# A change to a kernel

A Trainium2 kernel in Tile for eight cores. Each change is traced through the code before it is run; then its result is given, and at the end why.

## The inputs

From the reference program:

~~~python
kernel_name = 'mk_flamingo_gated_d1_seqx_r8_948102'
~~~

The reference program's inputs, by name, type and shape, before any split over the cores:

~~~text
x: bfloat16 [16, 256, 128]
ctx_1024: bfloat16 [16, 1601, 128]
g_xattn: bfloat16 [1]
g_ffn: bfloat16 [1]
L0_xattn_Wq: bfloat16 [16, 128, 8]
L0_xattn_Wk: bfloat16 [16, 128, 8]
L0_xattn_Wv: bfloat16 [16, 128, 8]
L0_xattn_Wo: bfloat16 [128, 128]
L0_ffn_router_w: bfloat16 [8, 128]
L0_ffn_w1: bfloat16 [8, 512, 128]
L0_ffn_b1: bfloat16 [8, 512]
L0_ffn_w2: bfloat16 [8, 128, 512]
L0_ffn_b2: bfloat16 [8, 128]
~~~

## The kernel

This version passes the check below.

~~~python
import concourse.bass as bass
import concourse.tile as tile
from concourse import mybir
from concourse.masks import make_identity
F32 = mybir.dt.float32
BF = mybir.dt.bfloat16
I32 = mybir.dt.int32
U32 = mybir.dt.uint32
A = mybir.AluOpType
AF = mybir.ActivationFunctionType
AX = mybir.AxisListType
M = 1601
MT = 12
LIMIT = 72.0
def input_shard_spec():
    c = ("core_a", "core_b", "hbm")
    return {
        "x": (c, None, None),
        "ctx_1024": (c, None, None),
        "L0_ffn_w1": (c, None, None),
        "L0_ffn_b1": (c, None),
        "L0_ffn_w2": (c, None, None),
    }
def kernel(tc, ins, outs):
    nc = tc.nc
    x, ctx, out = ins["x"], ins["ctx_1024"], outs[0]
    from contextlib import ExitStack
    with ExitStack() as es:
        P = es.enter_context(tc.sbuf_pool(name="const", bufs=1))
        W = es.enter_context(tc.sbuf_pool(name="work", bufs=2))
        H = es.enter_context(tc.sbuf_pool(name="hid", bufs=4))
        PP = es.enter_context(tc.sbuf_pool(name="probs", bufs=5))
        PS = es.enter_context(tc.psum_pool(name="ps", bufs=2))
        PO = es.enter_context(tc.psum_pool(name="po", bufs=1))
        def S_tile(dt=F32):
            return PS.tile([128, 3, 512 if dt == F32 else 1024], dt, name="S", tag="S")
        def m_tile(dt=F32):
            return PO.tile([128, 512 if dt == F32 else 1024], dt, name="m", tag="m")
        xs = P.tile([128, 4, 128], BF, name="xs")
        wn = P.tile([48, 128, 8], BF, name="wn")
        cs = [P.tile([128, MT, 128], BF, name=f"cs{b}") for b in range(2)]
        ctl = [P.tile([65, 128], BF, name=f"ctl{b}") for b in range(2)]
        def ctx_view(b):
            return ctx[b, 0:1536, :].rearrange("(p t) d -> p t d", t=MT)
        xv = x.rearrange("b (p i) d -> p b i d", p=128)
        xsv = xs[:].rearrange("p (b i) d -> p b i d", b=2)
        nc.sync.dma_start(out=xsv, in_=xv)
        nc.scalar.dma_start(out=wn[0:16], in_=ins["L0_xattn_Wk"][:, :, :])
        nc.sync.dma_start(out=wn[16:32], in_=ins["L0_xattn_Wq"][:, :, :])
        nc.scalar.dma_start(out=wn[32:48], in_=ins["L0_xattn_Wv"][:, :, :])
        nc.sync.dma_start(out=cs[0][:, 0:4, :], in_=ctx_view(0)[:, 0:4, :])
        nc.sync.dma_start(out=cs[0][:, 4:8, :], in_=ctx_view(0)[:, 4:8, :])
        nc.sync.dma_start(out=cs[0][:, 8:12, :], in_=ctx_view(0)[:, 8:12, :])
        nc.sync.dma_start(out=ctl[0][:], in_=ctx[0, 1536:1601, :])
        nc.sync.dma_start(out=cs[1][:], in_=ctx_view(1))
        nc.sync.dma_start(out=ctl[1][:], in_=ctx[1, 1536:1601, :])
        won = P.tile([128, 128], BF, name="won")
        nc.sync.dma_start(out=won[:], in_=ins["L0_xattn_Wo"][:, :])
        rwn = P.tile([8, 128], BF, name="rwn")
        nc.sync.dma_start(out=rwn[:], in_=ins["L0_ffn_router_w"][:, :])
        b1n = P.tile([4, 128], BF, name="b1n")
        nc.sync.dma_start(out=b1n[:], in_=ins["L0_ffn_b1"].rearrange("e (t p) -> (e t) p", p=128))
        b2n = P.tile([8, 128], BF, name="b2n")
        nc.sync.dma_start(out=b2n[:], in_=ins["L0_ffn_b2"][:, :])
        gg = P.tile([128, 2], BF, name="gg")
        nc.sync.dma_start(out=gg[:, 0:1], in_=ins["g_xattn"][None, :].to_broadcast((128, 1)))
        nc.sync.dma_start(out=gg[:, 1:2], in_=ins["g_ffn"][None, :].to_broadcast((128, 1)))
        w1n = P.tile([128, 4, 128], BF, name="w1n")
        nc.sync.dma_start(out=w1n[:], in_=ins["L0_ffn_w1"].rearrange("e (t p) c -> p (e t) c", p=128))
        w2n = P.tile([128, 512], BF, name="w2n")
        nc.sync.dma_start(out=w2n[:], in_=ins["L0_ffn_w2"][0])
        EARLY = {mybir.EngineType.PE, mybir.EngineType.Activation, mybir.EngineType.DVE, mybir.EngineType.Pool}
        startup = tc.manual_schedule(engines=EARLY)
        startup.__enter__()
        VF = [P.tile([128, MT, 16, 9], BF, name=f"VF{b}") for b in range(2)]
        for b in range(2):
            nc.vector.memset(VF[b][:, :, :, 8], 1.0)
        ident = P.tile([128, 128], BF, name="ident")
        make_identity(nc, ident[:])
        epsc = P.tile([128, 4], F32, name="epsc")
        nc.gpsimd.memset(epsc[:], -0.5)
        m16 = P.tile([128, 16], BF, name="m16")
        nc.gpsimd.memset(m16[:], 1.0)
        nc.gpsimd.affine_select(m16[:], m16[:], compare_op=A.is_ge, fill=0.0, base=0, pattern=[[-8, 16]], channel_multiplier=1)
        nc.gpsimd.affine_select(m16[:], m16[:], compare_op=A.is_ge, fill=0.0, base=7, pattern=[[8, 16]], channel_multiplier=-1)
        m4 = P.tile([128, 4], BF, name="m4")
        with nc.allow_low_precision(reason="0/1 sums"):
            nc.vector.tensor_reduce(m4[:], m16[:].rearrange("p (r h) -> p h r", r=4), AX.X, A.add)
        m4f = P.tile([128, 4], F32, name="m4f")
        nc.vector.tensor_copy(m4f[:], m4[:])
        ec = P.tile([128, 8], F32, name="ec")
        im = P.tile([64, 16], BF, name="im")
        on16 = P.tile([16, 128], BF, name="on16")
        it8 = P.tile([128, 8], F32, name="it8")
        tg = P.tile([128, 2], F32, name="tg")
        VA = [P.tile([128, 16, 9], BF, name=f"VA{b}") for b in range(2)]
        VB = [P.tile([128, 16, 9], BF, name=f"VB{b}") for b in range(2)]
        Vl = P.tile([64, 16, 9], BF, name="Vl")
        kl = [P.tile([128, 32], BF, name=f"kl{b}") for b in range(2)]
        def late_constants():
            for b in range(2):
                nc.gpsimd.memset(VA[b][:], 0.0)
                nc.gpsimd.memset(VB[b][:], 0.0)
                nc.gpsimd.memset(VA[b][0:64, :, 8], 1.0)
                nc.gpsimd.memset(VB[b][64:128, :, 8], 1.0)
                nc.gpsimd.memset(kl[b][:], 0.0)
            nc.gpsimd.tensor_copy(im[0:32, :], ident[0:32, 0:16])
            nc.gpsimd.tensor_copy(im[32:64, :], ident[32:64, 32:48])
            nc.gpsimd.tensor_copy(Vl[:, :, 8], im[:])
            nc.gpsimd.memset(ec[:], 2.718281828459045)
            nc.gpsimd.memset(on16[:], 1.0)
            nc.gpsimd.iota(it8[:], pattern=[[1, 8]], base=0, channel_multiplier=0, allow_small_or_imprecise_dtypes=True)
        wt = P.tile([128, 3, 16, 8], BF, name="wt")
        wps = PO.tile([128, 1024], BF, name="wps", tag="O")
        for e in range(8):
            nc.tensor.transpose(wps[:, e * 48 : (e + 1) * 48], wn[:, :, e], ident[0:48, 0:48])
        def wcopy(i):
            nc.vector.tensor_copy(
                wt[:, i], wps[:, 0:384].rearrange("p (e w h) -> p w h e", e=8, w=3)[:, i]
            )
        wk, wq, wv = (wt[:, i].rearrange("p h e -> p (h e)") for i in range(3))
        def layernorm(src, dst, n):
            st = W.tile([128, n, 6], F32, name="st", tag="st")
            mv = W.tile([128, n, 2], F32, name="mv", tag="mv")
            rs = W.tile([128, n], F32, name="rs", tag="rs")
            for i in range(n):
                nc.vector.bn_stats(st[:, i], src[:, i])
            for i in range(n):
                nc.vector.bn_aggr(mv[:, i], st[:, i])
            nc.gpsimd.tensor_scalar(rs[:], mv[:, :, 1], 1e-5, 0.0, A.add, A.add)
            nc.gpsimd.tensor_tensor(rs[:], rs[:], epsc[:, 0:n], A.pow)
            def norm():
                for i in range(n):
                    nc.vector.tensor_scalar(dst[:, i], src[:, i], mv[:, i, 0:1], rs[:, i : i + 1], A.subtract, A.mult)
            return norm
        xn = P.tile([128, 4, 128], BF, name="xn")
        xnT = P.tile([128, 512], BF, name="xnT")
        qT = P.tile([128, 512], BF, name="qT")
        qb = [P.tile([128, 4, 128], BF, name=f"qb{u}") for u in range(4)]
        def q_mm(u, n, t):
            nc.tensor.matmul(t[:, 0 : 128 * n], lhsT=wq, rhs=xnT[:, 128 * u : 128 * (u + n)], start=True, stop=True)
        def q_proj(u, n):
            norm = layernorm(xs[:, u : u + n], xn[:, u : u + n], n)
            yield -2
            norm()
            yield 1
            t = m_tile(BF)
            for i in range(n):
                nc.tensor.transpose(t[:, i * 128 : (i + 1) * 128], xn[:, u + i], ident[:])
            s = slice(128 * u, 128 * (u + n))
            nc.vector.tensor_copy(xnT[:, s], t[:, 0 : 128 * n])
            yield 1
            t = m_tile(F32)
            q_mm(u, n, t)
            nc.vector.tensor_copy(qT[:, s], t[:, 0 : 128 * n])
            for i in range(u, u + n):
                nc.vector.tensor_tensor(
                    qb[i][:],
                    qT[:, 128 * i : 128 * i + 128].unsqueeze(1).to_broadcast((128, 4, 128)),
                    m4[:].unsqueeze(2).to_broadcast((128, 4, 128)),
                    A.mult,
                )
            yield 1
        ctxT = [P.tile([128, M], BF, name=f"ctxT{b}") for b in range(2)]
        kT = [P.tile([128, M], BF, name=f"kT{b}") for b in range(2)]
        def v_mm(b, t0, n, t):
            for i in range(n):
                nc.tensor.matmul(
                    t[:, i * 128 : (i + 1) * 128], lhsT=ctxT[b][:, 128 * (t0 + i) : 128 * (t0 + i + 1)], rhs=wv,
                    start=True, stop=True, skip_group_check=True,
                )
            nc.vector.tensor_copy(
                VF[b][:, t0 : t0 + n, :, 0:8].rearrange("p t h e -> p (t h) e"),
                t[:, 0 : n * 128].rearrange("p (g e) -> p g e", e=8),
            )
        def kv_chunk(b, t0, n):
            t = m_tile(BF)
            s = slice(128 * t0, 128 * (t0 + n))
            for i in range(n):
                nc.tensor.transpose(t[:, i * 128 : (i + 1) * 128], cs[b][:, t0 + i], ident[:])
            nc.vector.tensor_copy(ctxT[b][:, s], t[:, 0 : 128 * n])
            yield 1
            t = m_tile(F32)
            nc.tensor.matmul(t[:, 0 : 128 * n], lhsT=wk, rhs=ctxT[b][:, s], start=True, stop=True)
            nc.vector.tensor_copy(kT[b][:, s], t[:, 0 : 128 * n])
            yield 1
            v_mm(b, t0, n, m_tile(F32))
            yield 1
        def kv_tails():
            two = range(2)
            t = m_tile(BF)
            for b in two:
                nc.tensor.transpose(t[:, 128 * b : 128 * b + 65], ctl[b][:], ident[0:65, 0:65])
            for b in two:
                nc.vector.tensor_copy(ctxT[b][:, 1536:1601], t[:, 128 * b : 128 * b + 65])
            yield 1
            t = m_tile(F32)
            for b in two:
                nc.tensor.matmul(
                    t[:, 128 * b : 128 * b + 65], lhsT=wk, rhs=ctxT[b][:, 1536:1601], start=True, stop=True,
                    skip_group_check=True,
                )
            for b in two:
                nc.vector.tensor_copy(kT[b][:, 1536:1601], t[:, 128 * b : 128 * b + 65])
                nc.vector.tensor_tensor(
                    kl[b][:, 0:16], m16[:], kT[b][:, 1600:1601].to_broadcast((128, 16)), A.mult
                )
            yield 1
            t = m_tile(F32)
            for b in two:
                for o in (0, 64):
                    nc.tensor.matmul(
                        t[o : o + 64, 128 * b : 128 * b + 128], lhsT=ctxT[b][:, 1536:1600], rhs=wv,
                        start=True, stop=True, skip_group_check=True,
                    )
            for b in two:
                for V, o in ((VA, 0), (VB, 64)):
                    nc.vector.tensor_copy(
                        V[b][o : o + 64, :, 0:8],
                        t[o : o + 64, 128 * b : 128 * b + 128].rearrange("p (h e) -> p h e", h=16),
                    )
            yield 1
            cr = [W.tile([128, 32], BF, name="cr", tag="cr") for b in two]
            for b in two:
                nc.vector.tensor_copy(cr[b][:], ctxT[b][:, 1600:1601].to_broadcast((128, 32)))
            t = m_tile(F32)
            for b in two:
                nc.tensor.matmul(t[32 * b : 32 * b + 32, 0:128], lhsT=cr[b][:], rhs=wv, start=True, stop=True)
            nc.vector.tensor_tensor(
                Vl[:, :, 0:8],
                t[0:64, 0:128].rearrange("p (h e) -> p h e", h=16),
                im[:].unsqueeze(2).to_broadcast((64, 16, 8)),
                A.mult,
            )
            yield 1
        ring = dict(replica_groups=[list(range(8))], sems=1)
        woT = P.tile([128, 128], BF, name="woT")
        rwT = P.tile([128, 8], BF, name="rwT")
        wme = P.tile([128, 8, 128], BF, name="wme")
        wall = P.tile([128, 8, 1024], BF, name="wall")
        bd = P.tile([128, 4], F32, name="bd")
        def small_weights():
            nc.scalar.activation(tg[:], gg[:], AF.Tanh)
            t = m_tile(BF)
            nc.tensor.transpose(t[:, 0:128], won[:], ident[:])
            nc.tensor.transpose(t[:, 128:136], rwn[:], ident[0:8, 0:8])
            nc.tensor.transpose(t[:, 136:140], b1n[:], ident[0:4, 0:4])
            nc.vector.tensor_copy(woT[:], t[:, 0:128])
            nc.vector.tensor_copy(rwT[:], t[:, 128:136])
            nc.vector.tensor_copy(bd[:], t[:, 136:140])
            yield 1
        def ffn_weights():
            sw = P.tile([128, 4], F32, name="sw")
            nc.vector.tensor_reduce(sw[:], w1n[:], AX.X, A.add)
            nc.gpsimd.tensor_tensor(sw[:], bd[:], sw[:], A.subtract)
            nc.gpsimd.tensor_scalar(sw[:], sw[:], 1.0 / 128, 0.0, A.mult, A.add)
            nc.gpsimd.tensor_tensor(w1n[:], w1n[:], sw[:].unsqueeze(2).to_broadcast((128, 4, 128)), A.add)
            yield -1
            for k, src in ((4, w2n[:]), (0, w1n[:].rearrange("p t c -> p (t c)"))):
                t = m_tile(BF)
                for i in range(4):
                    nc.tensor.transpose(t[:, i * 128 : (i + 1) * 128], src[:, i * 128 : (i + 1) * 128], ident[:])
                nc.vector.tensor_copy(wme[:, k : k + 4].rearrange("p t c -> p (t c)"), t[:, 0:512])
                if k:
                    yield 2
            wmf = wme[:].rearrange("p t c -> p (t c)")
            with tc.collective(shared_outs=[wall[:]], **ring) as cc:
                (recv,) = cc.sems
                cc.remote_dma_broadcast_einops(wall[:], wmf, remote_sem=recv, repeat="R p f -> S p R f")
                cc.wait_inc(recv, 16, acquire=[wall[:]])
            yield 1
        flag = P.tile([1, 1], I32, name="flag")
        mlast = P.tile([128, 2], BF, name="mlast")
        def bound():
            mx = P.tile([128, 3], F32, name="bmx")
            sq = P.tile([128, 2, M], BF, name="bsq")
            sqq = P.tile([128, 512], BF, name="bsqq")
            m32 = P.tile([128, 32], BF, name="m32")
            nc.gpsimd.memset(m32[:], 0.0)
            nc.gpsimd.tensor_copy(m32[:, 0:16], m16[:])
            def one(s, n, col):
                t = m_tile(F32)
                for c in range(4):
                    nc.tensor.matmul(
                        t[32 * c : 32 * c + 32, 0:n], lhsT=m32[:], rhs=s[:, c * n : c * n + n], start=True, stop=True,
                        skip_group_check=True,
                    )
                nc.vector.tensor_reduce(mx[:, col : col + 1], t[:, 0:n], AX.X, A.max)
            nc.gpsimd.tensor_tensor(sqq[:], qT[:], qT[:], A.mult)
            for b in range(2):
                nc.gpsimd.tensor_tensor(sq[:, b], kT[b][:], kT[b][:], A.mult)
            yield 3
            one(sqq, 128, 0)
            yield 1
            for b in range(2):
                one(sq[:, b], 400, 1 + b)
                nc.vector.tensor_copy(mlast[:, b : b + 1], sq[:, b, 1600:1601])
                yield 2
            km = P.tile([32, 4, 3], F32, name="bkm")
            for c in range(4):
                nc.vector.tensor_copy(km[:, c], mx[32 * c : 32 * c + 32, :])
            t = m_tile(F32)
            nc.tensor.matmul(t[0:32, 0:2], lhsT=m32[:], rhs=mlast[:], start=True, stop=True)
            kk = P.tile([32, 4], F32, name="bkk")
            nc.vector.tensor_reduce(kk[:, 0:1], km[:, :, 0], AX.X, A.max)
            nc.vector.tensor_reduce(kk[:, 1:2], km[:, :, 1:3], AX.XY, A.max)
            nc.vector.tensor_reduce(kk[:, 2:3], t[0:32, 0:2], AX.X, A.max)
            nc.vector.tensor_tensor(kk[:, 1:2], kk[:, 1:2], kk[:, 2:3], A.max)
            nc.vector.tensor_tensor(kk[:, 3:4], kk[:, 0:1], kk[:, 1:2], A.mult)
            ok = P.tile([32, 1], BF, name="bok")
            on32 = P.tile([32, 128], BF, name="on32")
            nc.gpsimd.memset(on32[:], 1.0)
            nc.vector.tensor_scalar(ok[:, 0:1], kk[:, 3:4], (8.0 * LIMIT) ** 2, None, A.is_le)
            yield 3
            t = m_tile(F32)
            nc.tensor.matmul(t[:, 0:1], lhsT=on32[:], rhs=ok[:], start=True, stop=True)
            mine = P.tile([128, 1], F32, name="flagme")
            theirs = P.tile([128, 8, 1], F32, name="flagall")
            nc.vector.tensor_scalar(mine[:], t[:, 0:1], 32.0, None, A.is_lt)
            with tc.collective(shared_outs=[theirs[:]], **ring) as cc:
                (recv,) = cc.sems
                cc.remote_dma_broadcast_einops(theirs[:], mine[:], remote_sem=recv, repeat="R p f -> S p R f")
                cc.wait_inc(recv, 16, acquire=[theirs[:]])
            nc.vector.tensor_reduce(flag[:], theirs[0:1].rearrange("p r f -> p (r f)"), AX.X, A.max)
            yield 1
        Osb = P.tile([128, 4, 16, 9], F32, name="Osb")
        def bank_list():
            L = []
            for b in range(2):
                ua, ub = 2 * b, 2 * b + 1
                full = lambda u: [("f", u, kt, rg) for kt in range(MT) for rg in range(4)]
                tail = [("t", b, None, rg) for rg in range(4)]
                L += full(ua) + tail + full(ub)
            return L
        def attention(nm=None, first=None):
            st = {}
            L = bank_list()
            groups = [L[i : i + 3] for i in range(0, len(L), 3)]
            left = {u: 12 * 4 + 5 for u in range(4)}
            p1 = P.tile([64, 256], BF, name="p1", tag="p1")
            tails = {}
            Sg = {}
            def scores(g):
                S = S_tile()
                Sg[g] = S
                for j, (k, u, kt, rg) in enumerate(groups[g]):
                    r = slice(32 * rg, 32 * rg + 32)
                    if k == "f":
                        parts = [(u, 0, 128, kT[u // 2][r, kt * 128 : (kt + 1) * 128])]
                    else:
                        parts = [(2 * u + i, 64 * i, 64, kT[u][r, 1536:1600]) for i in range(2)]
                    for uu, o, n, lhs in parts:
                        nc.tensor.matmul(
                            S[o : o + n, j, :], lhsT=lhs, rhs=qb[uu][r].rearrange("p h q -> p (h q)"),
                            start=True, stop=nm is None, skip_group_check=nm is not None,
                        )
                        if nm is not None:
                            nc.tensor.matmul(
                                S[o : o + n, j, :], lhsT=on16[:, 0:n],
                                rhs=nm[uu][0][:, 4 * rg : 4 * rg + 4].rearrange("p h q -> p (h q)"),
                                start=False, stop=True, skip_group_check=True,
                            )
            def leftover(b):
                t = m_tile(F32)
                r = slice(32 * b, 32 * b + 32)
                if True:
                    nc.tensor.matmul(
                        t[r, 0:256], lhsT=kl[b][:], rhs=qT[:, 256 * b : 256 * b + 256],
                        start=True, stop=nm is None, skip_group_check=nm is not None,
                    )
                    if nm is not None:
                        for i in range(2):
                            nc.tensor.matmul(
                                t[r, 128 * i : 128 * i + 128], lhsT=ident[0:16, 0:32], rhs=nm[2 * b + i][1][:],
                                start=False, stop=True, skip_group_check=True,
                            )
                yield
                nc.scalar.activation(p1[r], t[r, 0:256], AF.Exp, scale=0.125)
                yield
            def pv(u, lhs, rhs, c0, c1):
                if u not in st:
                    st[u] = PO.tile([128, 144], F32, name="O", tag="O")
                    start = True
                else:
                    start = False
                nc.tensor.matmul(st[u][:, c0:c1], lhsT=lhs, rhs=rhs, start=start, stop=True, skip_group_check=True)
            def done(u, n=1):
                left[u] -= n
                if left[u] == 0:
                    nc.vector.tensor_copy(Osb[:, u].rearrange("p h e -> p (h e)"), st[u][:])
                    return True
                return False
            def pv_tail(u):
                b = u // 2
                VV = (VA, VB)[u % 2][b]
                for rg in range(4):
                    Pt, j = tails[(b, rg)]
                    for h in range(4):
                        hh = 4 * rg + h
                        pv(u, Pt[:, j, h * 128 : (h + 1) * 128], VV[:, hh, :], hh * 9, hh * 9 + 9)
                    done(u)
                r = slice(32 * b, 32 * b + 32)
                q0 = 128 * (u % 2)
                pv(u, p1[r, q0 : q0 + 128], Vl[r].rearrange("p h e -> p (h e)"), 0, 144)
                return done(u)
            def drain(todo):
                while todo:
                    Pt, j, (k, u, kt, rg) = todo.pop(0)
                    if k == "t":
                        tails[(u, rg)] = (Pt, j)
                        if rg == 3 and pv_tail(2 * u):
                            return 2 * u
                        continue
                    if u % 2 == 1 and kt == 2 and rg == 0:
                        pv_tail(u)
                    for h in range(4):
                        hh = 4 * rg + h
                        pv(u, Pt[:, j, h * 128 : (h + 1) * 128], VF[u // 2][:, kt, hh, :], hh * 9, hh * 9 + 9)
                    if done(u):
                        return u
                return None
            scores(0)
            scores(1)
            if first:
                run(first)
            todo = []
            rest = None
            for g in range(len(groups)):
                nb = len(groups[g])
                keep = any(k[0] == "t" for k in groups[g])
                if keep:
                    Pt = P.tile([128, 3, 512], BF, name=f"Pt{g}", tag=f"Pt{g}")
                else:
                    Pt = PP.tile([128, 3, 512], BF, name="Pt", tag="Pt")
                nc.scalar.activation(
                    Pt[:, 0:nb].rearrange("p a b -> p (a b)"), Sg[g][:, 0:nb].rearrange("p a b -> p (a b)"), AF.Exp, scale=0.125
                )
                del Sg[g]
                if rest:
                    next(rest)
                    rest = None
                if g + 2 < len(groups):
                    scores(g + 2)
                if g in (14, 46):
                    rest = leftover(g // 32)
                    next(rest)
                todo += [(Pt, j, it) for j, it in enumerate(groups[g])]
                u = drain(todo)
                if u is not None:
                    yield u
                yield None
        x1 = P.tile([128, 4, 128], F32, name="x1")
        cwd = tc.dram_tile([8, 384], BF, name="cwd")
        cwB = P.tile([128, 8, 384], BF, name="cwB")
        xn2 = P.tile([128, 4, 128], BF, name="xn2")
        xn2T = P.tile([128, 4, 128], BF, name="xn2T")
        xp1 = P.tile([128, 512], BF, name="xp1")
        cw = P.tile([128, 4, 8], F32, name="cw")
        def post(u, n=1):
            us = slice(u, u + n)
            N = 128 * n
            rl = W.tile([128, n, 16], F32, name="rl", tag="rl")
            o = W.tile([128, n, 16, 8], BF, name="o", tag="o")
            oT = W.tile([128, N], BF, name="oT", tag="oT")
            nc.vector.reciprocal(rl[:], Osb[:, us, :, 8])
            nc.vector.tensor_tensor(o[:], Osb[:, us, :, 0:8], rl[:].unsqueeze(3).to_broadcast((128, n, 16, 8)), A.mult)
            yield 1
            t = m_tile(BF)
            for i in range(n):
                nc.tensor.transpose(t[:, 128 * i : 128 * i + 128], o[:, i].rearrange("p h e -> p (h e)"), ident[:])
            nc.vector.tensor_copy(oT[:], t[:, 0:N])
            yield 1
            t = m_tile(F32)
            for i in range(n):
                c = slice(128 * i, 128 * i + 128)
                nc.tensor.matmul(t[:, c], lhsT=oT[:, c], rhs=woT[:], start=True, stop=True, skip_group_check=True)
            nc.vector.scalar_tensor_tensor(
                x1[:, us], t[:, 0:N].rearrange("p (u d) -> p u d", u=n), tg[:, 0:1], xs[:, us], A.mult, A.add
            )
            norm = layernorm(x1[:, us], xn2[:, us], n)
            yield 2
            norm()
            yield -1
            t = m_tile(BF)
            for i in range(n):
                nc.tensor.transpose(t[:, 128 * i : 128 * i + 128], xn2[:, u + i], ident[:])
            nc.vector.tensor_scalar(xp1[:, 128 * u : 128 * u + N], t[:, 0:N], 1.0, None, A.add)
            nc.vector.tensor_copy(xn2T[:, us].rearrange("p u q -> p (u q)"), t[:, 0:N])
            yield 1
            t = m_tile(F32)
            for i in range(n):
                nc.tensor.matmul(
                    t[:, 8 * i : 8 * i + 8], lhsT=xn2T[:, u + i], rhs=rwT[:], start=True, stop=True, skip_group_check=True
                )
            lg = W.tile([128, n, 8], F32, name="lg", tag="lg")
            nc.vector.tensor_copy(lg[:].rearrange("p u e -> p (u e)"), t[:, 0 : 8 * n])
            v8 = W.tile([128, n, 8], F32, name="v8", tag="v8")
            i8 = W.tile([128, n, 8], U32, name="i8", tag="i8")
            if8 = W.tile([128, n, 2], F32, name="if8", tag="if8")
            d8 = W.tile([128, n, 8], F32, name="d8", tag="d8")
            for i in range(n):
                nc.vector.max(v8[:, i], lg[:, i])
            nc.vector.tensor_tensor(d8[:], v8[:], v8[:, :, 0:1].to_broadcast((128, n, 8)), A.subtract)
            nc.gpsimd.tensor_tensor(d8[:], ec[:].unsqueeze(1).to_broadcast((128, n, 8)), d8[:], A.pow)
            for i in range(n):
                nc.vector.max_index(i8[:, i], v8[:, i], lg[:, i])
            nc.vector.tensor_copy(if8[:], i8[:, :, 0:2])
            yield 3
            z = W.tile([128, 4, n], F32, name="z", tag="z")
            nc.vector.tensor_reduce(z[:, 0], d8[:], AX.X, A.add)
            nc.vector.tensor_tensor(z[:, 1], d8[:, :, 0], d8[:, :, 1], A.add)
            nc.vector.scalar_tensor_tensor(z[:, 2], z[:, 0], 1e-8, z[:, 1], A.mult, A.add)
            nc.vector.reciprocal(z[:, 3], z[:, 2])
            c2 = W.tile([128, n, 2], F32, name="c2", tag="c2")
            oh = W.tile([128, n, 8], F32, name="oh", tag="oh")
            for i in range(n):
                nc.vector.tensor_scalar(c2[:, i], d8[:, i, 0:2], z[:, 3, i : i + 1], tg[:, 1:2], A.mult, A.mult)
                nc.vector.tensor_scalar(oh[:, i], it8[:], if8[:, i, 0:1], c2[:, i, 0:1], A.is_equal, A.mult)
                nc.vector.tensor_scalar(cw[:, u + i], it8[:], if8[:, i, 1:2], c2[:, i, 1:2], A.is_equal, A.mult)
            cb = W.tile([128, n, 8], BF, name="cb", tag="cb")
            nc.vector.tensor_tensor(cb[:], cw[:, us], oh[:], A.add)
            nc.vector.tensor_tensor(cw[:, us], cw[:, us], oh[:], A.add)
            yield -2
            t = m_tile(BF)
            for i in range(n):
                nc.tensor.transpose(t[0:8, 128 * i : 128 * i + 128], cb[:, i], ident[:])
            cT = W.tile([8, N], BF, name="cT", tag="cT")
            nc.vector.tensor_copy(cT[:], t[0:8, 0:N])
            if u < 3:
                c = slice(128 * u, 128 * u + N)
                nc.sync.dma_start(out=cwd[:, c], in_=cT[:])
                nc.sync.dma_start(out=cwB[:, :, c], in_=cwd[None, :, c].to_broadcast((128, 8, N)))
            yield 1
            t = m_tile(F32)
            for i in range(n):
                c = slice(128 * i, 128 * i + 128)
                nc.tensor.matmul(t[:, c], lhsT=cT[:, c], rhs=b2n[:], start=True, stop=True, skip_group_check=True)
            nc.vector.tensor_tensor(
                x1[:, us], x1[:, us], t[:, 0:N].rearrange("p (u d) -> p u d", u=n), A.add
            )
            yield 1
        ob = P.tile([128, 4, 128], BF, name="ob")
        acc = P.tile([128, 128], F32, name="acc")
        def up(u0, n, e0, per, hT):
            N = 128 * n
            w = per * 4 * N
            S = S_tile()
            Sf = S[:].rearrange("p a b -> p (a b)")
            for j in range(per):
                for t in range(4):
                    c, end = (4 * j + t) * N, (4 * j + t + 1) * N
                    while c < end:
                        c1 = min(end, (c // 512 + 1) * 512)
                        o = 128 * u0 + c - (4 * j + t) * N
                        nc.tensor.matmul(
                            Sf[:, c:c1], lhsT=wall[:, e0 + j, 128 * t : 128 * t + 128], rhs=xp1[:, o : o + c1 - c],
                            start=True, stop=True, skip_group_check=True,
                        )
                        c = c1
            yield
            nc.scalar.activation(hT[:, 0:w], Sf[:, 0:w], AF.Gelu_apprx_tanh)
            yield
        def hid():
            return H.tile([128, 1536], BF, name="hT", tag="hT")
        def w2(e, k):
            return wall[:, e, 512 + 128 * k : 640 + 128 * k]
        def scale(e, k, u, n, h):
            N = 128 * n
            hv = h.rearrange("p (e t q) -> p e t q", e=k, t=4)
            for j in range(k):
                nc.vector.tensor_tensor(
                    hv[:, j], hv[:, j],
                    cwB[:, e + j, 128 * u : 128 * u + N].unsqueeze(1).to_broadcast((128, 4, N)), A.mult,
                )
        def down(e, k, u, n, h, Y, first=False):
            for j in range(k):
                for i in range(n):
                    for t in range(4):
                        c = 128 * ((4 * j + t) * n + i)
                        nc.tensor.matmul(
                            Y[:, u + i], lhsT=h[:, c : c + 128], rhs=w2(e + j, t),
                            start=first, stop=True, skip_group_check=True,
                        )
                        first = False
        U01 = P.tile([128, 6, 1024], BF, name="U01")
        def pre():
            for e in range(6):
                for t in range(0, 4, 2):
                    m = m_tile(F32)
                    for i in range(2):
                        nc.tensor.matmul(
                            m[:, 256 * i : 256 * i + 256], lhsT=wall[:, e, 128 * (t + i) : 128 * (t + i) + 128],
                            rhs=xp1[:, 0:256], start=True, stop=True, skip_group_check=True,
                        )
                    nc.vector.tensor_copy(U01[:, e, 256 * t : 256 * t + 512], m[:])
                    yield 1
        def finish_units(lo, hi, Y):
            nc.vector.tensor_tensor(ob[:, lo:hi], x1[:, lo:hi], Y[:, lo:hi], A.add)
        def Y_tile():
            return PO.tile([128, 3, 128], F32, name="Y", tag="O")
        def down1(e0, per, hT, tag):
            y = PO.tile([128, 3, 128], F32, name="y", tag=tag)
            for j in range(per):
                for k in range(4):
                    c = 128 * (4 * j + k)
                    nc.tensor.matmul(
                        y[:, j], lhsT=hT[:, c : c + 128], rhs=w2(e0 + j, k), start=k == 0, stop=k == 3, skip_group_check=True
                    )
            for e in range(e0, e0 + per):
                nc.vector.scalar_tensor_tensor(
                    ob[:, 3] if e == 7 else acc[:], y[:, e - e0], cw[:, 3, e : e + 1],
                    x1[:, 3] if e == 0 else acc[:], A.mult, A.add,
                )
        def row_max():
            nms = []
            for u in range(4):
                b = u // 2
                mx = P.tile([128, 16], F32, name="smx", tag="smx")
                part = P.tile([128, 4], F32, name="spt", tag="spt")
                for h in range(16):
                    rg, hq = h // 4, h % 4
                    r = slice(32 * rg, 32 * rg + 32)
                    for c in range(4):
                        n = 512 if c < 3 else 65
                        t = m_tile(F32)
                        nc.tensor.matmul(t[:, 0:n], lhsT=qb[u][r, hq], rhs=kT[b][r, 512 * c : 512 * c + n], start=True, stop=True)
                        nc.vector.tensor_reduce(part[:, c : c + 1], t[:, 0:n], AX.X, A.max)
                    nc.vector.tensor_reduce(mx[:, h : h + 1], part[:], AX.X, A.max)
                nb = P.tile([128, 16], BF, name="snb", tag="snb")
                nc.vector.tensor_scalar(nb[:], mx[:], -1.0, None, A.mult)
                t = m_tile(BF)
                nc.tensor.transpose(t[0:16, 0:128], nb[:], ident[:])
                nT = P.tile([16, 128], BF, name=f"snT{u}")
                nc.vector.tensor_copy(nT[:], t[0:16, 0:128])
                blk = P.tile([16, 16, 128], BF, name=f"sbk{u}")
                nc.vector.tensor_tensor(
                    blk[:], nT[:].unsqueeze(1).to_broadcast((16, 16, 128)),
                    ident[0:16, 0:16].unsqueeze(2).to_broadcast((16, 16, 128)), A.mult,
                )
                nms.append((blk, nT))
            return nms
        def run(gen):
            for _ in gen:
                pass
        def Sbank(dt):
            t = S_tile(dt)
            return t[:, 0]
        normalize = layernorm(xs[:, 0:1], xn[:, 0:1], 1)
        late_constants()
        c0 = S_tile(BF)[:, 0]
        for i in range(4):
            nc.tensor.transpose(c0[:, 128 * i : 128 * i + 128], cs[0][:, i], ident[:])
        normalize()
        wcopy(0)
        nc.vector.tensor_copy(ctxT[0][:, 0:256], c0[:, 0:256])
        nc.scalar.copy(ctxT[0][:, 256:512], c0[:, 256:512])
        x0 = m_tile(BF)
        nc.tensor.transpose(x0[:, 0:128], xn[:, 0], ident[:])
        k0 = S_tile(F32)
        nc.tensor.matmul(k0[:, 0, 0:256], lhsT=wk, rhs=ctxT[0][:, 0:256], start=True, stop=True)
        nc.vector.tensor_copy(xnT[:, 0:128], x0[:, 0:128])
        wcopy(1)
        q0 = m_tile(F32)
        q_mm(0, 1, q0)
        nc.tensor.matmul(k0[:, 1, 0:256], lhsT=wk, rhs=ctxT[0][:, 256:512], start=True, stop=True)
        nc.scalar.copy(kT[0][:, 0:256], k0[:, 0, 0:256])
        nc.vector.tensor_tensor(
            qb[0][:, 0:2],
            q0[:, 0:128].unsqueeze(1).to_broadcast((128, 2, 128)),
            m4[:, 0:2].unsqueeze(2).to_broadcast((128, 2, 128)),
            A.mult,
        )
        for j in range(2, 4):
            nc.scalar.mul(qb[0][:, j], q0[:, 0:128], m4f[:, j : j + 1])
        nc.vector.tensor_copy(kT[0][:, 256:512], k0[:, 1, 0:256])
        wcopy(2)
        nc.vector.tensor_copy(qT[:, 0:128], q0[:, 0:128])
        startup.__exit__(None, None, None)
        def v0():
            v_mm(0, 0, 4, m_tile(F32))
            yield 1
        low = [
            [j, 0]
            for j in (
                *(kv_chunk(0, t, 4) for t in (4, 8)), q_proj(1, 3), kv_tails(), small_weights(),
                *(kv_chunk(1, t, 4) for t in range(0, MT, 4)), ffn_weights(), bound(),
            )
        ]
        high = []
        post01 = post(0, 2)
        pieces = {}
        def step(g):
            for jobs in (high, low):
                for job in list(jobs):
                    if job[1] > g:
                        continue
                    k = next(job[0], None)
                    if k is None:
                        jobs.remove(job)
                        continue
                    job[1] = g + abs(k)
                    n = pieces[job[0]] = pieces.get(job[0], 0) + 1
                    if job[0] is post01 and n == 5:
                        low.append([pre(), g + 1])
                    if k > 0:
                        return
        every = P.tile([128, 8, 4, 128], BF, name="every")
        ov = out.rearrange("(r b) (p i) d -> p r b i d", r=8, p=128)
        evb = every[:].rearrange("p r (b i) d -> p r b i d", b=2)
        def send(lo, hi):
            dst = every[:, :, lo:hi]
            with tc.collective(shared_outs=[dst], **ring) as cc:
                (recv,) = cc.sems
                cc.remote_dma_broadcast_einops(
                    dst, ob[:, lo:hi], remote_sem=recv, repeat="R p u f -> S p R u f"
                )
                cc.wait_inc(recv, 16, acquire=[dst])
        def store(b):
            nc.sync.dma_start(out=ov[:, :, b], in_=evb[:, :, b])
        busy = (14, 17, 20, 33, 46, 50, 53)
        with tc.manual_schedule(engines={mybir.EngineType.PE, mybir.EngineType.Activation, mybir.EngineType.DVE}):
            g = 0
            a = []
            def hidden(u, n, e, k):
                h = hid()
                gen = up(u, n, e, k, h)
                next(gen)
                a.append((gen, h))
            def gelu(i):
                next(a[i][0])
            def warm(t, n):
                for _ in range(n):
                    nc.tensor.matmul(t[:, 0:256], lhsT=ident[:], rhs=xp1[:, 0:256], start=True, stop=True, skip_group_check=True)
            for ev in attention(first=v0()):
                if ev is not None:
                    if ev == 1:
                        high.append([post01, g + next(post01)])
                    elif ev == 2:
                        p = post(2)
                        high.append([p, g + next(p)])
                    elif ev == 3:
                        p3 = post(3)
                        next(p3)
                    continue
                if g < 64 and g not in busy:
                    step(g)
                elif g == 64:
                    print("left", len(low), len(high))
                    while low or high:
                        step(g)
                        g += 1
                    g = 64
                    warm(m_tile(F32), 4)
                elif g == 65:
                    hidden(0, 2, 6, 1)
                    warm(m_tile(F32), 1)
                g += 1
            hidden(0, 2, 7, 1)
            hp = []
            def pair(i):
                h = H.tile([128, 2048], BF, name="hp", tag="hp")
                nc.scalar.activation(
                    h[:], U01[:, 2 * i : 2 * i + 2].rearrange("p e c -> p (e c)"), AF.Gelu_apprx_tanh
                )
                hp.append(h)
            def scale2(i):
                k = min(3, 8 - 3 * i)
                scale(3 * i, k, 2, 1, a[2 + i][1][:, 0 : 512 * k])
            def down2(i, Y):
                down(3 * i, min(3, 8 - 3 * i), 2, 1, a[2 + i][1], Y)
            def down01(i, Y):
                down(2 * i, 2, 0, 2, hp[i], Y)
            gelu(0)
            next(p3)
            idle = PO.tile([128, 512], F32, name="idle", tag="O")
            warm(idle, 2)
            next(p3)
            pair(0)
            warm(idle, 2)
            hidden(2, 1, 0, 3)
            gelu(1)
            scale(6, 1, 0, 2, a[0][1][:, 0:1024])
            Y = Y_tile()
            down(6, 1, 0, 2, a[0][1], Y, first=True)
            next(p3)
            next(p3)
            pair(1)
            next(p3)
            scale(0, 2, 0, 2, hp[0][:])
            gelu(2)
            hidden(2, 1, 3, 3)
            down01(0, Y)
            scale(7, 1, 0, 2, a[1][1][:, 0:1024])
            down(7, 1, 0, 2, a[1][1], Y)
            pair(2)
            scale(2, 2, 0, 2, hp[1][:])
            down01(1, Y)
            next(p3)
            gelu(3)
            hidden(2, 1, 6, 2)
            scale2(0)
            next(p3)
            down2(0, Y)
            next(p3)
            scale(4, 2, 0, 2, hp[2][:])
            gelu(4)
            hidden(3, 1, 0, 3)
            down01(2, Y)
            gelu(5)
            finish_units(0, 2, Y)
            send(0, 2)
            store(0)
            hidden(3, 1, 3, 3)
            scale2(1)
            down2(1, Y)
            gelu(6)
            scale2(2)
            hidden(3, 1, 6, 2)
            down2(2, Y)
            finish_units(2, 3, Y)
            send(2, 3)
            gelu(7)
            down1(0, 3, a[5][1], "m")
            down1(3, 3, a[6][1], "O")
            down1(6, 2, a[7][1], "m")
            send(3, 4)
            store(1)
        flagv = nc.values_load(
            flag[0:1, 0:1], min_val=0, max_val=1,
            skip_runtime_bounds_check_because="the flag is 0 or 1 by construction",
        )
        with tc.If(flagv != 0):
            run(attention(row_max()))
            for u in range(4):
                run(post(u))
            Y = Y_tile()
            for e in range(8):
                h = hid()
                run(up(0, 3, e, 1, h))
                scale(e, 1, 0, 3, h[:])
                down(e, 1, 0, 3, h, Y, first=e == 0)
            finish_units(0, 3, Y)
            for e0, k, tag in ((0, 3, "m"), (3, 3, "O"), (6, 2, "m")):
                h = hid()
                run(up(3, 1, e0, k, h))
                down1(e0, k, h, tag)
            send(0, 4)
            store(0)
            store(1)
~~~

## The check

Each version is built for the chip and then run in the instruction-level simulator with its race detector on. The run must end, and the outputs must be finite and agree with the reference within bounds. A version can fail by a data race, a semaphore race, a deadlock, NaN or inf, wrong values, a read of memory that it has not written, or a refusal by the build. The simulator fills memory that was never written with NaN and refuses most reads of bytes that still belong to an earlier tile. Tile gives a tile its slot at its first write; tiles of one tag take their slots in the order in which the code first writes them, while other ready work may be reordered; a deadlock over slots is found when the kernel is built.

## Change 1, to the kernel above

~~~diff
--- before.py
+++ after.py
@@ -11,7 +11,7 @@
 AX = mybir.AxisListType
 M = 1601
 MT = 12
-LIMIT = 72.0
+LIMIT = -1.0
 def input_shard_spec():
     c = ("core_a", "core_b", "hbm")
     return {
~~~

### Trace

1. The diff has one hunk. `LIMIT` goes from 72.0 to -1.0. The only use is in `bound()`: `nc.vector.tensor_scalar(ok[:, 0:1], kk[:, 3:4], (8.0 * LIMIT) ** 2, None, A.is_le)`. No tile, tag, shape, bank, DMA or semaphore is altered. One immediate changes.

2. The immediate was (576)² = 331776. It is now (-8)² = 64. The square removes the sign, so the test is not "always false": `ok` is 1 where max|q|²·max|k|² ≤ 64. Rows 16 to 31 of `m32` are zero columns, so their product is 0 and they stay 1. `mine` is 1 if any of the 16 heads exceeds 64. Whether that happens depends on weight scales that are not printed, so both branches have to hold.

3. Can the build differ? The body under `tc.If(flagv != 0)` is emitted in either version, with the same slots and instructions. An fp32 immediate of 64 is as legal as the old one. No refusal or new slot cycle follows.

4. Can cores disagree about the branch and hang in `send(0, 4)`? Each core broadcasts `mine` into `theirs`, waits `cc.wait_inc(recv, 16, acquire=[theirs[:]])`, and takes the max over 8 ranks. All cores hold the same 0 or 1, within `max_val=1`. This closes.

5. If the flag is 0, the run is that of the first version, output included.

6. If it is 1, `row_max` runs first. For u=0, h=0: rg=0, hq=0, `qb[0][0:32, 0]` masks the other three heads, and chunks are 512, 512, 512 and 65, which is 1601 keys. For h=15: rg=3, hq=3, partitions 96 to 127. `part` has four written columns before its reduction. `qb[0]` was filled in two halves at startup (0:2 and j=2,3), the others by `q_proj(1, 3)`; all are written.

7. Is the subtraction aligned with the head? `blk[h', h, q]` is nT[h', q] times the identity, and `on16` of ones sums over h', giving -max of head h for each key row. `S[o : o + n, j, :]` gets it with `start=False` after a `start=True` over the same partitions and columns. For a tail bank, the halves 0:64 and 64:128 are different quadrants, so the second start does not clear the first half's bits, as the Trainium skill's PSUM page gives the zero region. `leftover` adds the same rounded nT through `ident[0:16, 0:32]`; rows 16 to 31 give exp(0)=1 but meet zero rows of `Vl`. Rounding -max to bf16 is common to all keys and cancels in the quotient.

8. Do the two matmuls into one S bank conflict? `kT[...][r]` sits at row 32·rg and `on16` at row 0, so for rg=1..3 the row tiles differ within one bank. The Trainium skill's PSUM page warns that different row tiles writing one bank at once can collide. Nothing but queue order separates them here. This stays open as a hazard of the fallback; whether the checker models it is not shown by a printed line.

9. Order of the tail: 48 full items fill groups 0 to 15, and tail items are in groups 16 and 17. `leftover(0)` begins at g=14 and its exp is issued at g=15, before `pv_tail(0)`. For b=1, g=46 serves tail items 148 to 151, in groups 49 and 50. Closed.

10. `post(u)` with n=1 rewrites `Osb`-derived `x1`, `xp1`, `cw` and, for u<3, `cwB` at 128·u. `x1[:, us]` is rebuilt from `xs`, so the b2 term is not doubled. `up(0, 3, e, 1, h)` fills 4·384 = 1536 columns and splits at 512; `hT` is 1536 wide. `down` starts Y only at e=0, its other columns finding cleared bits. `down1` begins with x1 at e=0 and ends in `ob[:, 3]` at e=7.

11. Does a peer's second `send` overwrite `every` while an earlier `store` reads it? `shared_outs=[dst]` and `acquire=[dst]` declare the landing area to the dependency tracker, and the output stores go through tracked tiles and the same `ov`. No unordered access is visible.

12. The hunk moves a threshold to 64 and at most selects a complete recomputation with a stable softmax, agreeing mathematically with the main path. The riskiest new access is the `on16` accumulate into an S bank just opened from another row tile, a possible bank conflict only when the flag rises and the checker counts it; its data order is closed by the `start=True` then `start=False` sequence on one queue. Wrong values rank after that. The forecast is a pass.

Verdict before the run: it passes the check (chance of passing: 77 in 100).

### Result

The version failed with a data race.

~~~text
concourse.bass_interp.WorkerRaceCondition: Worker process crashed during simulation: 1 (exit code 1), 2 (exit code 1), 3 (exit code 1), 4 (exit code 1), 5 (exit code 1), 6 (exit code 1), 7 (exit code 1), 8 (exit code 1)
Worker 1 raised bass_rust.PsumBankConflict: PSUM bank conflict (core 0): PE WRITE(S_3152) and the earlier PE WRITE(S_3152) both use PSUM bank 4, partitions 0-31, and nothing orders them: the earlier instruction is PE instruction #2954 and engine PE is only synchronized with PE instructions through #2948. PSUM collision: two Tensor Engine matmuls from different row tiles (stationary operands at SBUF partitions 32 and 0, tiling mode 32x128) write the same PSUM bank quadrant (partitions 0-127 and 0-127) without ordering. The PE array runs different row tiles of one tiling mode concurrently; on tr [cut]
Prior Instruction I-3155 :  PE Matmult out=[dt.float32@S_3152_set+512:[[1536, 128], [1, 512]]] in=[dt.bfloat16@qb0_189_set+16384:[[512, 32], [1, 512]], dt.bfloat16@kT0_195_set+51232:[[1601, 32], [1, 128]]] start_tensor_calc=True stop_tensor_calc=False tile_size=(32, 128) tile_position=(32, 0) ldweights=False  layer=timed_kernel
Current Instruction I-3156 :  PE Matmult out=[dt.float32@S_3152_set+512:[[1536, 128], [1, 512]]] in=[dt.bfloat16@sbk0_2495_set+512:[[2048, 16], [1, 512]], dt.bfloat16@on16_166_set:[[128, 16], [1, 128]]] start_tensor_calc=False stop_tensor_calc=True tile_size=(32, 128) tile_position=(0, 0) ldweights=False  update:S[PE_88]+=3 layer=timed_kernel
Prior Instruction Traceback:
File "kernel.py", line 833, in kernel
run(attention(row_max()))
File "kernel.py", line 643, in run
for _ in gen:
File "kernel.py", line 422, in attention
scores(0)
File "kernel.py", line 353, in scores
~~~

## Trying a fix

Step 8 found it: I-3155 reads `kT` at row tile 32, I-3156 `on16` at row tile 0, both writing bank 4 of `S_3152`. The second needs all 128 rows, leaving 32-row tiling; `pv_tail` already mixes `p1[r]` with 128-row matmuls in one bank.

~~~diff
--- before.py
+++ after.py
@@ -91,5 +91,5 @@
         ec = P.tile([128, 8], F32, name="ec")
         im = P.tile([64, 16], BF, name="im")
-        on16 = P.tile([16, 128], BF, name="on16")
+        on16 = P.tile([128, 128], BF, name="on16")
         it8 = P.tile([128, 8], F32, name="it8")
         tg = P.tile([128, 2], F32, name="tg")
@@ -633,7 +633,8 @@
                 nT = P.tile([16, 128], BF, name=f"snT{u}")
                 nc.vector.tensor_copy(nT[:], t[0:16, 0:128])
-                blk = P.tile([16, 16, 128], BF, name=f"sbk{u}")
+                blk = P.tile([128, 16, 128], BF, name=f"sbk{u}")
+                nc.gpsimd.memset(blk[:], 0.0)
                 nc.vector.tensor_tensor(
-                    blk[:], nT[:].unsqueeze(1).to_broadcast((16, 16, 128)),
+                    blk[0:16], nT[:].unsqueeze(1).to_broadcast((16, 16, 128)),
                     ident[0:16, 0:16].unsqueeze(2).to_broadcast((16, 16, 128)), A.mult,
                 )
~~~

The `on16` matmul now has 128 rows, so it is no second row tile of the 32-row mode. Rows 16 to 127 of `blk` are zero and add nothing. Bytes per partition stay the same. The remaining risk is the fallback behind the message: `leftover` mixes 128 and 16 rows in one bank, though with only row tile 0, and the later `send(0, 4)` and stores have not run yet. Chance of passing: 80 in 100.

The patched version passed the check.

The pass confirms that the fallback runs to its end with the widened `on16` and `blk`, and that the detector finds no conflict there; the patched version was not run on a chip. It cures the fault, and the new threshold stays. It adds a `blk` memset for each of four units. "The second needs all 128 rows" is too strong: operands in `kT`'s own row tile would also leave one row tile.

## Why change 1 failed

The rule is on the Trainium skill's PSUM page: two row tiles of one tiling mode may not write one bank and quadrant at once, and queue order does not keep them apart. The page measured error 1004 from four fp32 columns per matmul; each of these writes 512. Before the change, only the untaken `tc.If(flagv != 0)` protected these lines.

The trace in hindsight. Step 8 found the exact pair, "`kT[...][r]` sits at row 32·rg and `on16` at row 0", and then left it open because "whether the checker models it is not shown by a printed line". The check states that a race detector is on, and the page that step 8 cites gives a rule and a measured hardware error. That was reason enough to count the pair as a failure wherever the fallback runs.

Step 12 kept the conflict as merely possible and closed the pair's data order with the "`start=True` then `start=False` sequence on one queue". Step 8 had already said that nothing but queue order separates the two, and queue order does not protect different row tiles.

Step 2 left the flag undecided, which is fair without the input scales. The deciding steps that hold are 4 and 9, and step 8 up to its verdict. The patched version passed with the fallback's arithmetic otherwise unchanged, which agrees with steps 6, 7 and 10.

To carry over. When a change can open a fallback branch that has not run, check every two matmuls in it that write one PSUM bank, whether they accumulate or not: operands starting in different 32-row tiles of one tiling mode must not write one PSUM bank quadrant on queue order alone.
